# A change to a kernel

A Trainium2 kernel in Tile for eight cores. Each change is traced through the code before it is run; then its result is given, and at the end why.

## The inputs

From the reference program:

~~~python
kernel_name = 'mk_seq_postln_d1_jaxref_r4_0ec9a3'
~~~

The reference program's inputs, by name, type and shape, before any split over the cores:

~~~text
L0_attn_hidden_states: bfloat16 [4, 1024, 512]
L0_attn_Wq: bfloat16 [512, 512]
L0_attn_Wk: bfloat16 [512, 512]
L0_attn_Wv: bfloat16 [512, 512]
L0_attn_Wo: bfloat16 [512, 512]
L0_attn_learnable_bias: bfloat16 [32, 256]
L0_attn_softmax_offset: bfloat16 [32]
L0_ffn_weight: bfloat16 [512, 512]
L0_ffn_bias: bfloat16 [512]
~~~

## The kernel

This version passes the check below.

~~~python
import numpy as np
import ml_dtypes
import concourse.bass as bass
import concourse.tile as tile
from concourse import mybir
F32 = mybir.dt.float32
BF = mybir.dt.bfloat16
U32 = mybir.dt.uint32
ACT = mybir.ActivationFunctionType
ALU = mybir.AluOpType
AX = mybir.AxisListType
GROUPS = [list(range(8))]
S = 1024
D = 512
H = 16
HD = 16
NT = 4
S_BUFS, O_BUFS, M_BUFS = 3, 1, 1
def input_shard_spec():
    return {
        "L0_attn_hidden_states": (("core_a", "core_b"), None, None),
        "L0_attn_Wq": ("hbm", None),
        "L0_attn_Wk": ("hbm", None),
        "L0_attn_Wv": ("hbm", None),
        "L0_attn_learnable_bias": ("hbm", None),
        "L0_attn_softmax_offset": ("hbm",),
        "L0_ffn_weight": (("core_a", "core_b", "hbm"), None),
    }
def _tables():
    half = HD // 2
    inv = 1.0 / 10000.0 ** (np.arange(half, dtype=np.float32) / half)
    fr = np.outer(np.arange(S, dtype=np.float32), inv.astype(np.float32))
    c, s = np.cos(fr), np.sin(fr)
    p = np.arange(128) % HD
    cos = c[:, p % half].T
    sin = (np.where(p < half, -1.0, 1.0)[None, :] * s[:, p % half]).T
    cs = np.stack([cos, sin], axis=1)
    ident = np.eye(128)
    swap = np.zeros((128, 128))
    swap[np.arange(128), np.arange(128) ^ 8] = 1.0
    mats = np.stack([ident, swap, ident[::-1]], axis=1)
    mask = np.zeros((128, 8, 128))
    for h in range(8):
        mask[16 * h : 16 * h + 16, h, :] = 1.0
    f = lambda a: np.ascontiguousarray(a).astype(ml_dtypes.bfloat16)
    return f(cs), f(mats), f(mask)
def kernel(tc: tile.TileContext, ins: dict, outs: list) -> None:
    nc = tc.nc
    x = ins["L0_attn_hidden_states"]
    wq, wk, wv, wo = (ins["L0_attn_W" + c] for c in "qkvo")
    lb, off = ins["L0_attn_learnable_bias"], ins["L0_attn_softmax_offset"]
    wf, fb = ins["L0_ffn_weight"], ins["L0_ffn_bias"]
    out = outs[0]
    cs_np, mats_np, mask_np = _tables()
    cs_d = nc.inline_tensor(cs_np, name="rope_tab")
    mats_d = nc.inline_tensor(mats_np, name="mats_tab")
    mask_d = nc.inline_tensor(mask_np, name="mask_tab")
    pid = nc.partition_id()
    par = pid % 2
    bat = pid // 2
    from contextlib import ExitStack
    with ExitStack() as ctx:
        cst = ctx.enter_context(tc.sbuf_pool(name="cst", bufs=1))
        wk2 = ctx.enter_context(tc.sbuf_pool(name="wk2", bufs=2))
        ppool = ctx.enter_context(tc.sbuf_pool(name="ppool", bufs=8))
        ps_s = ctx.enter_context(tc.psum_pool(name="ps_s", bufs=S_BUFS))
        ps_o = ctx.enter_context(tc.psum_pool(name="ps_o", bufs=O_BUFS))
        ps_m = ctx.enter_context(tc.psum_pool(name="ps_m", bufs=M_BUFS))
        ROWL = 512
        epad = nc.dram_tensor("epad_d", [H, ROWL], BF)
        def ctile(shape, dt, name):
            return cst.tile(shape, dt, name=name)
        xr = x[0]
        lbt = ctile([H, 256], BF, "lbt")
        nc.scalar.dma_start(out=lbt[:], in_=lb[:, :])
        offb = ctile([128, H], BF, "offb")
        nc.scalar.dma_start(out=offb[:], in_=off[:].unsqueeze(0).to_broadcast([128, H]))
        wkT = ctile([128, 4, 256], BF, "wkT")
        wqT = ctile([128, 4, 256], BF, "wqT")
        wvT = ctile([128, 4, 256], BF, "wvT")
        woT = ctile([128, 4, 512], BF, "woT")
        xT = [ctile([128, 4, 256], BF, f"xT{t}") for t in range(NT)]
        cs = ctile([128, 2, S], BF, "cs")
        mats = ctile([128, 3, 128], BF, "mats")
        mask = ctile([128, 8, 128], BF, "mask")
        ident, swap, flip = mats[:, 0, :], mats[:, 1, :], mats[:, 2, :]
        nc.sync.dma_start_transpose(out=xT[0][:], in_=xr[0:256, :])
        nc.sync.dma_start_transpose(out=wkT[:], in_=wk[:, :])
        nc.scalar.dma_start(out=mats[:], in_=mats_d[:, :, :])
        nc.scalar.dma_start(out=cs[:, :, 0:256], in_=cs_d[:, :, 0:256])
        nc.sync.dma_start_transpose(out=wqT[:], in_=wq[:, :])
        nc.scalar.dma_start(out=mask[:], in_=mask_d[:, :, :])
        nc.sync.dma_start_transpose(out=wvT[:], in_=wv[:, :])
        warm = ctile([128, 512], BF, "warm")
        nc.gpsimd.memset(warm[:], 0.0)
        wps = ps_s.tile([128, 2, 512], F32, name="S")
        for i in range(9):
            nc.tensor.matmul(wps[:, i % 2, :], lhsT=warm[:, 0:128], rhs=warm[:], start=True, stop=True)
        ev = ctile([H, ROWL], BF, "ev")
        nc.vector.memset(ev[:, 0:128], 1.0)
        nc.vector.memset(ev[:, 384:ROWL], 0.0)
        nc.scalar.activation(ev[:, 128:384], lbt[:, ::-1], ACT.Exp)
        expoff = ctile([128, H], F32, "expoff")
        nc.scalar.activation(expoff[:], offb[:], ACT.Exp)
        nc.scalar.dma_start(out=epad[:, :], in_=ev[:])
        eb = ctile([128, H, 384], BF, "eb")
        for h0 in range(0, H, 8):
            base = epad[:, :]
            nc.scalar.dma_start(
                out=eb[:, h0 : h0 + 8, :],
                in_=bass.AP(tensor=base.tensor, offset=base.offset + h0 * ROWL,
                            ap=[[1, 128], [ROWL, 8], [1, 384]]),
            )
        nc.sync.dma_start_transpose(out=xT[1][:], in_=xr[256:512, :])
        nc.sync.dma_start(out=cs[:, :, 256:S], in_=cs_d[:, :, 256:S])
        for t in range(2, NT):
            nc.sync.dma_start_transpose(out=xT[t][:], in_=xr[256 * t : 256 * t + 256, :])
        nc.sync.dma_start_transpose(out=woT[:], in_=wo[:, :])
        wfr = ctile([64, 512], BF, "wfr")
        nc.sync.dma_start(out=wfr[:], in_=wf[:, :])
        fbias = ctile([128, 512], BF, "fbias")
        nc.sync.dma_start(out=fbias[:], in_=fb[:].unsqueeze(0).to_broadcast([128, 512]))
        xq = ctile([128, NT, 512], BF, "xq")
        for t in range(NT):
            src = xr[256 * t : 256 * t + 256, :]
            nc.sync.dma_start(out=xq[:, t, :], in_=src[bass.ds(par * 128, 128), :])
        mhalf = ctile([128, 1], F32, "mhalf")
        nc.vector.memset(mhalf[:], -0.5)
        def quant(src, outt, pool, P):
            am = pool.tile([P, 16], F32, name="q_am")
            nc.vector.tensor_reduce(
                out=am[:], in_=src.rearrange("p (g k) -> p g k", k=32), axis=AX.X,
                op=ALU.max, apply_absolute_value=True,
            )
            nc.vector.tensor_scalar_max(am[:], am[:], 1.1754943508222875e-38)
            sc = pool.tile([P, 16], F32, name="q_sc")
            nc.vector.tensor_scalar(
                out=sc[:].bitcast(U32), in0=am[:].bitcast(U32), scalar1=0x7F800000,
                scalar2=None, op0=ALU.bitwise_and,
            )
            s4 = pool.tile([P, 16], F32, name="q_s4")
            hi = pool.tile([P, 16], F32, name="q_hi")
            lo = pool.tile([P, 16], F32, name="q_lo")
            nc.vector.tensor_scalar_mul(s4[:], sc[:], 0.25)
            nc.vector.tensor_scalar_mul(hi[:], sc[:], 1.5)
            nc.vector.tensor_scalar_mul(lo[:], sc[:], -1.5)
            e = pool.tile([P, 512], F32, name="q_e")
            nc.vector.tensor_scalar(
                out=e[:].bitcast(U32), in0=src.bitcast(U32), scalar1=0x7F800000,
                scalar2=None, op0=ALU.bitwise_and,
            )
            g = lambda ap: ap.rearrange("p (g k) -> p g k", k=32)
            b = lambda ap: ap.unsqueeze(2).to_broadcast([P, 16, 32])
            nc.vector.tensor_tensor(out=g(e[:]), in0=g(e[:]), in1=b(s4[:]), op=ALU.max)
            r = pool.tile([P, 512], F32, name="q_r")
            C = 1.5 * 2.0**22
            nc.vector.scalar_tensor_tensor(out=r[:], in0=e[:], scalar=C, in1=src, op0=ALU.mult, op1=ALU.add)
            nc.vector.scalar_tensor_tensor(out=r[:], in0=e[:], scalar=-C, in1=r[:], op0=ALU.mult, op1=ALU.add)
            nc.vector.tensor_tensor(out=g(r[:]), in0=g(r[:]), in1=b(hi[:]), op=ALU.min)
            nc.vector.tensor_tensor(out=g(outt), in0=g(r[:]), in1=b(lo[:]), op=ALU.max)
        wfT = ctile([128, 8, 4, 64], BF, "wfT")
        def ffn_weight():
            wff = wk2.tile([64, 512], F32, name="x1")
            nc.gpsimd.tensor_copy(wff[:], wfr[:])
            wfq = wk2.tile([64, 512], BF, name="aq")
            quant(wff[:], wfq[:], wk2, 64)
            yield
            wfT_m = ctile([128, 4, 64], BF, "wfT_m")
            pt = ps_m.tile([128, 4, 64], BF, name="misc")
            for k in range(4):
                nc.tensor.transpose(pt[:, k, :], wfq[:, 128 * k : 128 * k + 128], ident[0:64, 0:64])
            nc.vector.tensor_copy(wfT_m[:], pt[:])
            with tc.collective(replica_groups=GROUPS, shared_outs=[wfT[:]], sems=1) as cc:
                (recv,) = cc.sems
                inc = cc.remote_dma_broadcast_einops(
                    wfT[:].rearrange("p s k n -> p s (k n)"),
                    wfT_m[:].rearrange("p k n -> p (k n)"), remote_sem=recv, repeat="R p f -> S p R f")
                cc.wait_inc(recv, inc, acquire=[wfT[:]])
            yield
        kT = [ctile([128, 2, 256], BF, f"kT{t}") for t in range(NT)]
        qm = [ctile([128, 2, 8, 128], BF, f"qm{n}") for n in range(8)]
        for n in range(2, 8):
            nc.gpsimd.memset(qm[n][:], 0.0)
        V = [ctile([128, 2, H, 17], BF, f"V{t}") for t in range(NT)]
        for t in range(NT):
            nc.gpsimd.memset(V[t][:, :, :, 16:17], 1.0)
        def proj(t):
            if t == 0:
                sa = ps_s.tile([128, 2, 512], F32, name="S")
                pss = iter([sa[:, 0, :], sa[:, 1, :]])
            def mps():
                if t == 0:
                    r = next(pss, None)
                    if r is not None:
                        return r
                return ps_m.tile([128, 512], F32, name="misc")[:]
            csv = [cs[:, i : i + 1, 256 * t : 256 * t + 256].to_broadcast([128, 2, 256]) for i in range(2)]
            def project(wT):
                ps = mps()
                for c in range(2):
                    for k in range(4):
                        nc.tensor.matmul(
                            ps[:, 256 * c : 256 * c + 256], lhsT=wT[:, k, 128 * c : 128 * c + 128],
                            rhs=xT[t][:, k, :], start=(k == 0), stop=(k == 3))
                    if c == 0:
                        yield None
                kb = wk2.tile([128, 2, 256], BF, name="kb")
                nc.scalar.copy(kb[:].rearrange("p c r -> p (c r)"), ps)
                if t == 0:
                    nc.tensor.matmul(ps, lhsT=swap, rhs=kb[:].rearrange("p c r -> p (c r)"), start=True, stop=True)
                    sw = ps.rearrange("p (c r) -> p c r", c=2)
                else:
                    sw_t = wk2.tile([128, 2, 256], BF, name="ksw")
                    for g in range(16):
                        q = g ^ 1
                        nc.sync.dma_start(out=sw_t[8 * g : 8 * g + 8], in_=kb[8 * q : 8 * q + 8])
                    sw = sw_t[:]
                yield kb, sw
            def rope(kb, sw, dst):
                m1 = wk2.tile([128, 2, 256], BF, name="m1")
                m2 = wk2.tile([128, 2, 256], BF, name="m2")
                eng = nc.vector if t == 0 else nc.gpsimd
                eng.tensor_tensor(out=m1[:], in0=kb[:], in1=csv[0], op=ALU.mult)
                nc.vector.tensor_tensor(out=m2[:], in0=sw, in1=csv[1], op=ALU.mult)
                nc.vector.tensor_tensor(out=dst, in0=m1[:], in1=m2[:], op=ALU.add)
            for kv in project(wqT):
                if kv is None:
                    yield
            qk_, qs_ = kv
            yield
            for kv in project(wkT):
                if kv is None:
                    yield
            kk_, ks_ = kv
            yield
            qr = wk2.tile([128, 2, 2, 128], BF, name="qr")
            rope(qk_, qs_, qr[:].rearrange("p c a r -> p c (a r)"))
            rope(kk_, ks_, kT[t][:])
            for a in range(2):
                n = 2 * t + a
                nc.vector.tensor_tensor(
                    out=qm[n][:], in0=qr[:, :, a, ::-1].unsqueeze(2).to_broadcast([128, 2, 8, 128]),
                    in1=mask[:].unsqueeze(1).to_broadcast([128, 2, 8, 128]), op=ALU.mult)
            yield
            ps = mps()
            for a in range(2):
                for k in range(4):
                    nc.tensor.matmul(
                        ps[:, 256 * a : 256 * a + 256], lhsT=xT[t][:, k, 128 * a : 128 * a + 128],
                        rhs=wvT[:, k, :], start=(k == 0), stop=(k == 3))
            nc.vector.tensor_copy(
                V[t][:, :, :, 0:16], ps.rearrange("p (a h d) -> p a h d", a=2, d=16))
            yield
        den_all = ctile([128, 8, H], F32, "den_all")
        mine_a = [ctile([128, 2, 2, 128], BF, f"mine_a{t}") for t in range(NT)]
        every_a = [ctile([128, 8, 512], BF, f"every_a{t}") for t in range(NT)]
        LAG = 3
        def tile_units(n):
            units = [(jb, ch) for jb in range(n, -1, -1) for ch in range(2)]
            if n == 7:
                pass
            return units
        def attention():
            pend = []
            Os = {}
            def finish(n):
                O = Os.pop(n)
                t, a = divmod(n, 2)
                dn = den_all[:, n, :]
                nc.vector.tensor_tensor(out=dn, in0=O[:, :, 16], in1=expoff[:], op=ALU.add)
                rc = wk2.tile([128, H], F32, name="rc")
                nc.vector.reciprocal(rc[:], dn)
                attn = wk2.tile([128, 256], BF, name="attn")
                nc.vector.tensor_tensor(
                    out=attn[:].rearrange("p (h d) -> p h d", d=16),
                    in0=O[:, :, 0:16], in1=rc[:].unsqueeze(2).to_broadcast([128, H, 16]), op=ALU.mult)
                pt = ps_m.tile([128, 2, 128], F32, name="misc")
                for k in range(2):
                    nc.tensor.matmul(pt[:, k, :], lhsT=attn[:, 128 * k : 128 * k + 128], rhs=flip,
                                     start=True, stop=True)
                nc.vector.tensor_copy(mine_a[t][:, a], pt[:])
                if a == 1:
                    exchange(t)
            def pv():
                n, jb, ch, P, first, last = pend.pop(0)
                if first and ch == 0:
                    Os[n] = ps_o.tile([128, H, 17], F32, name="O")
                O = Os[n]
                for h in range(8):
                    nc.tensor.matmul(
                        O[:, 8 * ch + h, :], lhsT=P[:, h, :], rhs=V[jb // 2][:, jb % 2, 8 * ch + h, :],
                        start=first and ch == 0 and h == 0, stop=last and ch == 1 and h == 7)
                if last and ch == 1:
                    finish(n)
            for n in range(8):
                us = tile_units(n)
                for i, (jb, ch) in enumerate(us):
                    st = ps_s.tile([128, 2, 512], F32, name="S")
                    for b in range(2):
                        nc.tensor.matmul(
                            st[:, b, :], lhsT=kT[jb // 2][:, ch, 128 * (jb % 2) : 128 * (jb % 2) + 128],
                            rhs=qm[n][:, ch, 4 * b : 4 * b + 4, :].rearrange("p h r -> p (h r)"),
                            start=True, stop=True)
                    P = ppool.tile([128, 8, 128], BF, name="P")
                    nc.scalar.activation(
                        P[:].rearrange("p h r -> p (h r)"), st[:].rearrange("p b c -> p (b c)"), ACT.Exp, scale=0.25)
                    dn = n - jb
                    if dn < 3:
                        nc.vector.tensor_tensor(
                            out=P[:], in0=P[:], in1=eb[:, 8 * ch : 8 * ch + 8, 128 * (2 - dn) : 128 * (2 - dn) + 128],
                            op=ALU.mult)
                    pend.append((n, jb, ch, P, i < 2, i >= len(us) - 2))
                    if len(pend) > LAG:
                        pv()
                    yield n
            while pend:
                pv()
            yield 8
        def exchange(t):
            with tc.collective(replica_groups=GROUPS, shared_outs=[every_a[t][:]], sems=1) as cc:
                (recv,) = cc.sems
                inc = cc.remote_dma_broadcast_einops(
                    every_a[t][:], mine_a[t][:].rearrange("p a c r -> p (a c r)"),
                    remote_sem=recv, repeat="R p f -> S p R f")
                cc.wait_inc(recv, inc, acquire=[every_a[t][:]])
        def layernorm(y, o):
            st = wk2.tile([128, 6], F32, name="bst")
            nc.vector.bn_stats(st[:], y[:])
            mv = wk2.tile([128, 2], F32, name="bmv")
            nc.vector.bn_aggr(mv[:], st[:])
            ve = wk2.tile([128, 1], F32, name="ve")
            nc.gpsimd.tensor_scalar_add(ve[:], mv[:, 1:2], 1e-5)
            rs = wk2.tile([128, 1], F32, name="rs")
            nc.gpsimd.tensor_tensor(out=rs[:], in0=ve[:], in1=mhalf[:], op=ALU.pow)
            nc.vector.tensor_scalar(out=o, in0=y[:], scalar1=mv[:, 0:1], scalar2=rs[:],
                                    op0=ALU.subtract, op1=ALU.mult)
        def post(t):
            attnT = wk2.tile([128, 4, 128], BF, name="attnT")
            nc.vector.tensor_copy(
                attnT[:].rearrange("p (s c) r -> p s (c r)", s=2),
                every_a[t][:].rearrange("p s (a f) -> p (s a) f", a=2)[:, bass.ds(4 * bat + par, 2, 2), :])
            ps = ps_m.tile([128, 512], F32, name="misc")
            for k in range(4):
                nc.tensor.matmul(ps[:], lhsT=attnT[:, k, :], rhs=woT[:, k, :], start=(k == 0), stop=(k == 3))
            y = wk2.tile([128, 512], F32, name="y")
            nc.vector.tensor_tensor(out=y[:], in0=ps[:], in1=xq[:, t, :], op=ALU.add)
            x1 = wk2.tile([128, 512], F32, name="x1")
            layernorm(y, x1[:])
            yield
            z = wk2.tile([128, 512], F32, name="z")
            nc.gpsimd.tensor_tensor(out=z[:], in0=x1[:], in1=fbias[:], op=ALU.add)
            a = wk2.tile([128, 512], BF, name="aq")
            quant(x1[:], a[:], wk2, 128)
            yield
            pt = ps_m.tile([128, 4, 128], BF, name="misc")
            for k in range(4):
                nc.tensor.transpose(pt[:, k, :], a[:, 128 * k : 128 * k + 128], ident)
            aT = wk2.tile([128, 4, 128], BF, name="aT")
            nc.vector.tensor_copy(aT[:], pt[:])
            ps = ps_m.tile([128, 512], F32, name="misc")
            for k in range(4):
                nc.tensor.matmul(ps[:], lhsT=aT[:, k, :], rhs=wfT[:, :, k, :], start=(k == 0), stop=(k == 3))
            y2 = wk2.tile([128, 512], F32, name="y2")
            nc.vector.tensor_tensor(out=y2[:], in0=ps[:], in1=z[:], op=ALU.add)
            yield
            mine = wk2.tile([128, 512], BF, name="mine")
            layernorm(y2, mine[:])
            every = wk2.tile([128, 8, 512], BF, name="every")
            with tc.collective(replica_groups=GROUPS, shared_outs=[every[:]], sems=1) as cc:
                (recv,) = cc.sems
                inc = cc.remote_dma_broadcast_einops(every[:], mine[:], remote_sem=recv, repeat="R p f -> S p R f")
                cc.wait_inc(recv, inc, acquire=[every[:]])
            for b in range(4):
                dst = out[b, 256 * t : 256 * t + 256, :].rearrange("(s p) c -> p s c", s=2)
                eng = nc.sync if b % 2 else nc.scalar
                eng.dma_start(out=dst, in_=every[:, 2 * b : 2 * b + 2, :])
        def drain(g):
            for _ in g:
                pass
        drain(proj(0))
        sides = {0: [proj(1)], 1: [proj(2), ffn_weight(), post(0)], 2: [proj(3), post(1)], 3: [post(2)]}
        nsteps = {0: 5, 1: 11, 2: 9, 3: 4}
        cur, done, cnt, queue = -1, 0, 0, []
        for n in attention():
            t = n // 2
            if t != cur:
                for g in queue:
                    drain(g)
                cur, done, cnt = t, 0, 0
                queue = list(sides.get(t, []))
                continue
            cnt += 1
            total = 8 * t + 6
            want = nsteps[t] * (cnt - LAG - 1) // (total - LAG - 1) if t == 3 else -(-cnt * nsteps[t] // total)
            while done < want and queue:
                if next(queue[0], "end") == "end":
                    queue.pop(0)
                    continue
                done += 1
        drain(post(3))
~~~

## The check

Each version is built for the chip and then run in the instruction-level simulator with its race detector on. The run must end, and the outputs must be finite and agree with the reference within bounds. A version can fail by a data race, a semaphore race, a deadlock, NaN or inf, wrong values, a read of memory that it has not written, or a refusal by the build. The simulator fills memory that was never written with NaN and refuses most reads of bytes that still belong to an earlier tile. Tile gives a tile its slot at its first write; tiles of one tag take their slots in the order in which the code first writes them, while other ready work may be reordered; a deadlock over slots is found when the kernel is built.

## Change 1, to the kernel above

~~~diff
--- before.py
+++ after.py
@@ -179,8 +179,6 @@
             yield
         kT = [ctile([128, 2, 256], BF, f"kT{t}") for t in range(NT)]
         qm = [ctile([128, 2, 8, 128], BF, f"qm{n}") for n in range(8)]
-        for n in range(2, 8):
-            nc.gpsimd.memset(qm[n][:], 0.0)
         V = [ctile([128, 2, H, 17], BF, f"V{t}") for t in range(NT)]
         for t in range(NT):
             nc.gpsimd.memset(V[t][:, :, :, 16:17], 1.0)
@@ -211,9 +209,10 @@
                     sw = ps.rearrange("p (c r) -> p c r", c=2)
                 else:
                     sw_t = wk2.tile([128, 2, 256], BF, name="ksw")
-                    for g in range(16):
-                        q = g ^ 1
-                        nc.sync.dma_start(out=sw_t[8 * g : 8 * g + 8], in_=kb[8 * q : 8 * q + 8])
+                    dv = sw_t[:].rearrange("(g s r) c q -> s g r (c q)", s=2, r=8)
+                    sv = kb[:].rearrange("(g s r) c q -> s g r (c q)", s=2, r=8)
+                    for s_ in range(2):
+                        nc.sync.dma_start(out=dv[s_], in_=sv[1 - s_])
                     sw = sw_t[:]
                 yield kb, sw
             def rope(kb, sw, dst):
@@ -372,8 +371,7 @@
                 cc.wait_inc(recv, inc, acquire=[every[:]])
             for b in range(4):
                 dst = out[b, 256 * t : 256 * t + 256, :].rearrange("(s p) c -> p s c", s=2)
-                eng = nc.sync if b % 2 else nc.scalar
-                eng.dma_start(out=dst, in_=every[:, 2 * b : 2 * b + 2, :])
+                nc.sync.dma_start(out=dst, in_=every[:, 2 * b : 2 * b + 2, :])
         def drain(g):
             for _ in g:
                 pass
~~~

### Trace

1. The hunks, in order.
   - Hunk 1 removes six `nc.gpsimd.memset(qm[n][:], 0.0)` calls, n = 2..7. It touches the `qm` tiles in pool `cst`.
   - Hunk 2 replaces sixteen 8-partition copies `kb` → `sw_t` with two copies through views `dv` and `sv`. It touches tags `kb` and `ksw` in `wk2` (bufs=2), for t = 1..3.
   - Hunk 3 issues all four output stores of `post(t)` from `nc.sync`; b = 0 and 2 were on `nc.scalar`.

2. Hunk 1: does any reader of `qm[n]` depend on the zeros? The writer is `nc.vector.tensor_tensor(out=qm[n][:], in0=..., in1=mask..., op=ALU.mult)` with shape [128, 2, 8, 128], which is the whole tile. For t = 0 it writes n = 0 and 1, which never had a memset. For t = 1 it writes n = 2 and 3, and for t = 3 it writes n = 6 and 7. The score matmul reads `qm[n][:, ch, 4 * b : 4 * b + 4, :]`, inside that range. Proj(1) drains before n = 2, because `for g in queue: drain(g)` runs when t changes. That generator step occurs after the first unit of the tile is yielded, so the ordering needs a check in the next step.

3. Attention yields after the first unit of n = 2 has been emitted, and the drain of proj(1) follows that yield. `nsteps[0]` is 5 with total = 6. At t = 0 there are 2 + 4 = 6 units; the first resets the queue and five count. At cnt = 5, want = -(-25 // 6) = 5.
   Proj yields once inside each of `project(wqT)` and `project(wkT)`, once after each, once after the masks and once after V. The first five yields cover q half, q, k half, k and the masks, so `qm[2]`, `qm[3]` and `kT[1]` are written in code before n = 2.
   For t = 1, total = 14 and nsteps = 11. The reset leaves 13 counts, and want at cnt = 13 is -(-143 // 14) = 11. Proj(2) takes six of these, so it is past its masks.
   For t = 2, total = 22 and nsteps = 9. At cnt = 21, want is -(-189 // 22) = 9, and proj(3) completes its six. The product writes every byte of `qm` before each first read, so the memsets were dead.

4. Hunk 3: is there a new queue cycle or a missing wait? The stores read `every` after `cc.wait_inc(recv, inc, acquire=[every[:]])`, and Tile derives the semaphores for an SP-issued store as it does for an ACT-issued one. The four stores write disjoint `out[b]` rows. SP and ACT both issue HWDGE DMAs, so the operand is legal. A later `ksw` copy may queue behind these stores, but b = 1 and 3 already did that, and all cores emit the same order. No wait on an unissued item appears.

5. Hunk 2: is the index arithmetic right in logical terms? Partition = 16g + 8s + r. `dv[0]` takes partitions 0–7, 16–23, ..., 112–119, and `sv[1]` takes 8–15, 24–31, ..., 120–127. Both are [8, 8, 512]. s_ = 1 gives the opposite. Read flatly, this equals the old q = g ^ 1 copy and covers all 128 partitions.

6. Are these operands legal SBUF DMA patterns? `dv[0]` has dim 0 of step 16 partitions, count 8, and dim 1 of step one partition, count 8, then 512 contiguous elements. The two partition dims cannot merge, since 8 × 1 is not 16. The Trainium skill's page on DMA says that an SBUF-side pattern whose non-leading dim steps whole partitions builds and runs but mis-addresses: the partition comes from dim 0 only and later steps run inside that partition's row. The exemption for a destination walked through a DGE shape register is not visible here.

7. Under that rule, trace s_ = 0 at t = 1. `sw_t` has a row of 2 × 256 × 2 = 1024 bytes. For g = 0, the destination stays on partition 0 at offsets 0, 1024, ..., 7168; only r = 0 is inside `sw_t`. The source starts on partition 8 and reads seven rows beyond `kb`. For g = 7 it is partition 112 from partition 120. s_ = 1 starts at partitions 8, 24, ..., 120. So of `sw_t` only partitions 0, 8, ..., 120 are filled, sixteen of 128.

8. The consumer is `eng`-independent: `nc.vector.tensor_tensor(out=m2[:], in0=sw, in1=csv[1], op=ALU.mult)` reads all 128 partitions. Partitions 1–7 of `sw_t` have no writer. The source reads beyond `kb` also touch bytes of other tiles, which Tile's tracking under the name `kb` does not order.

9. Hunks 1 and 3 close. Hunk 2 is the fault on the chip's addressing: the first event is a read past `kb` or of unwritten `sw_t`, ahead of any wrong output. The remaining doubt is whether the simulator addresses such a pattern flatly, in which case step 5 makes it correct. The forecast is a read of memory outside the tile or never written.

Verdict before the run: it reads memory that it has not written, or goes out of bounds (chance of passing: 38 in 100).

### Result

The version read memory that it had not written, or went out of bounds.

~~~text
concourse.bass_interp.WorkerFailure: Worker process crashed during simulation: 1 (exit code 1), 2 (exit code 1), 3 (exit code 1), 4 (exit code 1), 5 (exit code 1), 6 (exit code 1), 7 (exit code 1), 8 (exit code 1)
Worker 1 raised ValueError: kb_282: access pattern [[8192, 8], [1, 4096]] at element offset 4096, with 2-byte elements, spans bytes [0, 8192) of each partition, counted from the tensor's first byte there, but the tensor's bytes there are [0, 1024). On trn2 a run past the end does not wrap into the next partition: it lands on whatever is allocated after the tensor in the same one. Keep the access inside the tensor, or allocate one tensor that covers the whole range
(The other workers' errors are in this exception's `raised`, and on stderr.)
~~~

## Trying a fix

Steps 6 and 7 found it: `kb_282` is `sv[1]` (offset 4096 = 8 × 512), whose `r` and `(c q)` dims merged into `[1, 4096]`, hence 8192 bytes against 1024. `dv` has the same slip. The split of partitions must move to DRAM, keeping the two copies.

~~~diff
--- before.py
+++ after.py
@@ -210,8 +210,13 @@
                 else:
                     sw_t = wk2.tile([128, 2, 256], BF, name="ksw")
-                    dv = sw_t[:].rearrange("(g s r) c q -> s g r (c q)", s=2, r=8)
-                    sv = kb[:].rearrange("(g s r) c q -> s g r (c q)", s=2, r=8)
+                    which = int(wT is wkT)
+                    kd = nc.dram_tensor(f"swap_in_{t}_{which}", [128, 512], BF)
+                    sd = nc.dram_tensor(f"swap_out_{t}_{which}", [128, 512], BF)
+                    nc.sync.dma_start(out=kd[:, :], in_=kb[:].rearrange("p c q -> p (c q)"))
+                    dv = sd[:, :].rearrange("(g s r) f -> s g r f", s=2, r=8)
+                    sv = kd[:, :].rearrange("(g s r) f -> s g r f", s=2, r=8)
                     for s_ in range(2):
                         nc.sync.dma_start(out=dv[s_], in_=sv[1 - s_])
+                    nc.sync.dma_start(out=sw_t[:].rearrange("p c q -> p (c q)"), in_=sd[:, :])
                     sw = sw_t[:]
                 yield kb, sw
~~~

Both SBUF operands now have 128 partitions in dim 0 and 512 elements inside their own rows, while the grouped views step only through DRAM. Each swap has its own DRAM pair, so nothing is reused across the six calls. The new risk is ordering of store, two copies and load through DRAM; `epad` already relies on such tracking. Copies between DRAM tensors are untried here, but a pass is likely. Chance of passing: 87 in 100.

The patched version passed the check.

The run confirms that taking the grouped view off the SBUF operands cured the out-of-range access: SBUF operands keep to their rows and DRAM takes the regrouping. It ran together with hunks 1 and 3, so neither is proven alone; it was not run on a chip. The patch gives up the direct SBUF route and part of the saving: each swap now issues four DMAs in three dependent stages (the store, the two copies, the load) instead of two, against sixteen before. No other printed SBUF DMA has this view.

## Why change 1 failed

The deciding rule is in the Trainium skill's pages on DMA and SBUF: only dim 0 selects partitions. The earlier loop was protected because `kb[8 * q : 8 * q + 8]` and `sw_t[8 * g : 8 * g + 8]` step partitions by one row in dim 0 alone. By the skill's DMA page a chip would be harmed: neighbouring bytes are read and unrelated SBUF is overwritten.

The trace in hindsight. The forecast was right, by the true cause, which steps 6 and 7 decided.

Step 2 is false in "Proj(1) drains before n = 2": the drain follows the first unit of `n = 2`. Step 3 corrects it; its five yields, 11 and 9 recount correctly.

The result settles step 9's doubt about flat addressing, and its either-or: the read past `kb` comes first. The shape-register exemption in step 6 covers a destination only, so it could not save `sv`. Step 8's words on what Tile orders past `kb` were a guess; no run shows it.

The patched version keeps hunks 1 and 3 and passes, which agrees with steps 3 and 4 for the two together.

To carry over. When several SBUF copies are merged into one DMA through a rearranged view, write out its [step, count] list: if a dim after the first steps a whole row or more, or merges into a run longer than the row, the access runs on inside one partition, however correct the logical index mapping is. Only a destination walked through a DGE shape register may step partitions in later dims.
